# Masked attention pooling over 57 batches with hand-written semaphores: a six-deep token ring, a two-layer scoring network, and two half-ring output buffers stored by the sync queue

A Trainium2 kernel in raw Bass, reviewed for correctness before it was run.

## The reference

~~~python
import numpy as np
import jax
import jax.numpy as jnp
def _softmax(x, axis=-1):
    return jax.nn.softmax(x, axis=axis)
def _gelu(x):
    return jax.nn.gelu(x, approximate=True)
def _silu(x):
    return jax.nn.silu(x)
def _sigmoid(x):
    return jax.nn.sigmoid(x)
def _layernorm(x, axis=-1, eps=1e-05):
    m = jnp.mean(x, axis=axis, keepdims=True)
    v = jnp.var(x, axis=axis, keepdims=True)
    return (x - m) / jnp.sqrt(v + eps)
def _scatter_add(tgt, idx, src, axis=0):
    return tgt.at[idx].add(src)
def _segment_sum(src, seg, n):
    return jax.ops.segment_sum(src, seg, n)
kernel_name = 'mk_rec_standalone_d1_rec_r8_37c588'
def setup_inputs(seed: int=0):
    np.random.seed(seed)
    _w = jnp.asarray
    def _rec_inputs():
        import jax
        import jax.numpy as jnp
        _rk = jax.random.key(seed)
        r_behavior_embs = -0.000161372 + 0.999968 * jax.random.normal(jax.random.fold_in(_rk, 1), (2048, 200, 64), jnp.float32)
        r_pratical_seq_len = jax.random.randint(jax.random.fold_in(_rk, 2), (2048,), 1, 201, jnp.int32)
        return (r_behavior_embs, r_pratical_seq_len)
    r_behavior_embs, r_pratical_seq_len = _rec_inputs()
    def _L0_rec_setup():
        import jax, jax.numpy as jnp
        import numpy as np
        N, L, D, A, K = (1024, 200, 64, 5, 4)
        key = jax.random.key(seed)
        k1, k2, k3, k4, k5, k6 = jax.random.split(key, 6)
        return {'behavior_embs': jax.random.normal(k1, (N, L, D), dtype=jnp.float32), 'pratical_seq_len': jax.random.randint(k2, (N,), 1, L + 1), 'W1_w': jax.random.normal(k3, (A, D), dtype=jnp.float32) * (1.0 / np.sqrt(D)), 'W1_b': jax.random.normal(k4, (A,), dtype=jnp.float32) * 0.01, 'W2_w': jax.random.normal(k5, (K, A), dtype=jnp.float32) * (1.0 / np.sqrt(A)), 'W2_b': jax.random.normal(k6, (K,), dtype=jnp.float32) * 0.01}
    _L0_rec_all = _L0_rec_setup()
    _L0_rec_in = {k: v for k, v in _L0_rec_all.items() if k in ('W1_w', 'W1_b', 'W2_w', 'W2_b')}
    del _L0_rec_all
    return {'r_behavior_embs': r_behavior_embs, 'r_pratical_seq_len': r_pratical_seq_len, 'L0_rec_W1_w': _L0_rec_in['W1_w'], 'L0_rec_W1_b': _L0_rec_in['W1_b'], 'L0_rec_W2_w': _L0_rec_in['W2_w'], 'L0_rec_W2_b': _L0_rec_in['W2_b']}
def reference(r_behavior_embs, r_pratical_seq_len, L0_rec_W1_w, L0_rec_W1_b, L0_rec_W2_w, L0_rec_W2_b):
    import jax
    import jax.numpy as jnp
    def _L0_rec_ref(behavior_embs, pratical_seq_len, W1_w, W1_b, W2_w, W2_b):
        import jax, jax.numpy as jnp
        import numpy as np
        N, L, D, A, K = (1024, 200, 64, 5, 4)
        n, l, d = behavior_embs.shape
        valid = jnp.arange(l) < pratical_seq_len[:, None]
        h = behavior_embs
        s = jnp.tanh(jnp.einsum('nld,ad->nla', h, W1_w) + W1_b)
        s = jnp.einsum('nla,ka->nlk', s, W2_w) + W2_b
        s = jnp.where(valid[:, :, None], s, -jnp.inf)
        s = jnp.swapaxes(s, -1, -2)
        e = jnp.exp(s - jnp.max(s))
        denom = jnp.sum(e, axis=-1, keepdims=True)
        p = e / jnp.where(denom == 0, 1.0, denom)
        return jnp.einsum('nkl,nld->nkd', p, h)
    y = _L0_rec_ref(r_behavior_embs, r_pratical_seq_len, L0_rec_W1_w, L0_rec_W1_b, L0_rec_W2_w, L0_rec_W2_b)
    return y
_drawn_inputs = setup_inputs
def setup_inputs(seed=0):
    import zlib
    import numpy as np
    out = dict(_drawn_inputs(seed))
    spreads = {}
    factors = {'L0_rec_W1_b': 8.0, 'L0_rec_W2_b': 8.0}
    for name, (base, spread) in spreads.items():
        noise = np.random.default_rng([zlib.crc32(name.encode()), seed]).standard_normal(out[name].shape)
        drawn = base * np.exp(spread * noise) if base else spread * noise
        out[name] = jnp.asarray(drawn.astype(out[name].dtype))
    for name, factor in factors.items():
        out[name] = (out[name] * factor).astype(out[name].dtype)
    return out
~~~

## The kernel

A first version; none has passed the check yet.

The kernel pools 2048 sequences in batches of 36. Each batch is laid out as 120 partitions by 60 token slots, transposed on VectorE, scored by two matmul layers with a tanh between them, masked on GpSimd, exponentiated on ScalarE and pooled on TensorE. Five engines run as a software pipeline three batches deep, ordered by counting semaphores around a dynamic loop. Normalised results gather in two buffers of three batches each, so that one store group covers three batches. The final batch starts at row 2012 and overlaps its predecessor, so its store is held until the earlier one has landed.

~~~python
import concourse.bass as bass
from concourse import mybir
from contextlib import ExitStack
F32 = mybir.dt.float32
I32 = mybir.dt.int32
ALU = mybir.AluOpType
ACT = mybir.ActivationFunctionType
AX = mybir.AxisListType
N, L, D = 2048, 200, 64
A, K = 5, 4
P = 128
Q = 32
NQ = P // Q
SPAN = 40
T = L // SPAN
I = P // SPAN
PU = SPAN * I
G = 12
SLOTS = G * T
BS = G * I
NB = -(-N // BS)
LAST = N - BS
J = NQ
NJ = SLOTS // J
PAIRS = G // 2
ROWS = I * K
HB = D // Q
SH = 8
RING = 6
HALF = RING // 2
STORES = 16 * PAIRS * 2
LAG = 3
STEADY = NB - LAG
BIG = 1e30
MASK_PARTS = [6, 23, 40, NB]
assert SLOTS % J == 0 and STEADY % RING == 0 and LAST >= 0 and D == 2 * Q
C_SAMPLE = 0
C_IND = C_SAMPLE + I + 1
C_ONES = C_IND + I
C_SEL = C_ONES + 2 * ROWS
C_W1 = C_SEL + 2 * T * K
C_W2 = C_W1 + NQ
C_TOKEN = C_W2 + 2 * NQ * J * 2
C_START = C_TOKEN + T
C_EYE = C_START + 1
C_ALL = C_EYE + P
def shape_constants(np):
    c = np.zeros((P, C_ALL), np.float32)
    p = np.arange(P)
    used = p < PU
    for i in range(I):
        here = used & (p // SPAN == i)
        c[:, C_SAMPLE + i] = np.where(here, 0.0, -BIG)
        c[:, C_IND + i] = here
        for g in range(2):
            c[:, C_ONES + g * ROWS + i * K:C_ONES + g * ROWS + (i + 1) * K] = here[:, None]
    for q in range(NQ):
        c[Q * q:Q * q + Q, C_W1 + q] = 1
    row = p % Q
    for g in range(2):
        for k in range(K):
            mine = (row < 2 * ROWS) & (row // ROWS == g) & (row % K == k)
            for t in range(T):
                c[:, C_SEL + (t * 2 + g) * K + k] = mine
    for h in range(2):
        for q in range(NQ):
            for j in range(J):
                rows = slice(Q * j + A * q, Q * j + A * q + A)
                c[rows, C_W2 + (h * NQ + q) * 2 * J + (j // 2) * 4 + h * 2 + j % 2] = 1
    c[:, C_TOKEN:C_TOKEN + T] = np.arange(T) + 0.5
    c[:, C_START] = np.where(used, -T * (p % SPAN), 0)
    c[:, C_EYE:C_EYE + P] = np.eye(P)
    return c
def attention_pooling(nc, h, seq_len, w1, b1, w2, b2, consts, zeros, out):
    out_rows = out.rearrange("n k d -> (n k) d")
    def batch_of(first):
        return h[bass.ds(first, BS)].rearrange("(g i) (r t) d -> (i r) g (t d)", i=I, t=T)
    with ExitStack() as ctx:
        def sb(name, shape, dt=F32):
            return ctx.enter_context(nc.sbuf_tensor(name, shape, dt))
        def ps(name, width):
            return ctx.enter_context(nc.psum_tensor(name, [P, 512], F32))
        def sem(name):
            return ctx.enter_context(nc.semaphore(name))
        tokens = [sb(f"tokens{r}", [P, SLOTS * D]) for r in range(RING)]
        tokens_t = [sb(f"tokens_t{x}", [P, SLOTS * D]) for x in range(2)]
        hidden = [sb(f"hidden{x}", [P, NJ * Q]) for x in range(2)]
        scores = [sb(f"scores{x}", [P, J * 2 * SH * K]) for x in range(2)]
        token_mask = sb("token_mask", [P, NB * SLOTS])
        biased = sb("biased", [P, SLOTS * K])
        masked = [sb(f"masked{x}", [P, SLOTS * K + 1]) for x in range(2)]
        row_max = [sb(f"row_max{x}", [P, 1]) for x in range(2)]
        top = [sb(f"top{x}", [P, 1]) for x in range(2)]
        exp_bias = [sb(f"exp_bias{x}", [P, I + 1]) for x in range(2)]
        weights = [sb(f"weights{x}", [P, SLOTS * ROWS]) for x in range(2)]
        weights_plain = [sb(f"weights_plain{x}", [P, SLOTS * K]) for x in range(2)]
        own_sums = sb("own_sums", [P, 2 * 2 * T * K])
        denom = sb("denom", [P, 2])
        denom_safe = sb("denom_safe", [P, 2])
        inverse = [sb(f"inverse{x}", [P, 2]) for x in range(2)]
        pooled = [sb(f"pooled{x}", [P, HALF, 2 * 2 * D]) for x in range(2)]
        lengths = sb("lengths", [P, N], I32)
        left = sb("left", [P, NB * G])
        const = sb("const", [P, C_ALL])
        w1_cols = sb("w1_cols", [P, HB * A])
        w1_stat = sb("w1_stat", [P, HB * NQ * A])
        w2_cols = sb("w2_cols", [P, K])
        w2_stat = sb("w2_stat", [P, 2 * P])
        b1_rows = sb("b1_rows", [P, 1])
        b2_all = sb("b2_all", [P, K])
        layer1 = [ps(f"layer1_{x}", 512) for x in range(2)]
        layer2 = [ps(f"layer2_{x}", 512) for x in range(2)]
        sums = [ps(f"sums{x}", 512) for x in range(2)]
        denoms = [ps(f"denoms{x}", 512) for x in range(2)]
        loaded = [sem(f"loaded{r}") for r in range(RING)]
        loaded_first = [sem(f"loaded_first{j}") for j in range(J)]
        stored = [sem(f"stored{x}") for x in range(2)]
        small_loaded = sem("small_loaded")
        weights_loaded = sem("weights_loaded")
        weights2_loaded = sem("weights2_loaded")
        cleared = sem("cleared")
        left_ready = sem("left_ready")
        left_step = sem("left_step")
        stationary_ready = sem("stationary_ready")
        transposed = sem("transposed")
        layer1_done = sem("layer1_done")
        hidden_ready = sem("hidden_ready")
        layer2_done = sem("layer2_done")
        scores_ready = sem("scores_ready")
        mask_step = sem("mask_step")
        biased_ready = sem("biased_ready")
        masked_ready = sem("masked_ready")
        row_max_ready = sem("row_max_ready")
        max_spread = sem("max_spread")
        top_ready = sem("top_ready")
        exp_bias_ready = sem("exp_bias_ready")
        weights_ready = sem("weights_ready")
        denoms_done = sem("denoms_done")
        sums_done = sem("sums_done")
        own_sums_ready = sem("own_sums_ready")
        denom_step = sem("denom_step")
        inverse_ready = sem("inverse_ready")
        pooled_ready = sem("pooled_ready")
        CLEARS, SMALL, STATIONARY = 2 + 6 + 2, (2 + RING) * 16, NQ * HB + J + 1
        ind_rows = const[:, C_ONES:C_ONES + 2 * ROWS]
        stationary1 = w1_stat[:, :].rearrange("p (b m) -> p b m", b=HB)
        stationary2 = w2_stat[:, :].rearrange("p (h m) -> p h m", h=2)
        def after(eng, s, count):
            if not isinstance(count, int) or count > 0:
                eng.wait_ge(s, count)
        def steps(eng, work, end):
            for n in range(LAG):
                work(n, n % RING, n // RING)
            with eng.Fori(0, STEADY // RING) as i:
                for u in range(LAG, LAG + RING):
                    work(i * RING + u, u % RING, i + u // RING)
            for n in range(NB, end):
                work(n, n % RING, n // RING)
        block = ctx.enter_context(nc.Block())
        @block.sync
        def _(sp):
            def load(r, first):
                sp.dma_start(tokens[r][0:PU, :].rearrange("p (g n) -> p g n", g=G),
                             batch_of(first)).then_inc(loaded[r], 16)
            def store(b, half, slot, n, first):
                sp.wait_ge(pooled_ready, b + 1)
                dst = out_rows[bass.ds(first * K, n * BS * K)].rearrange(
                    "(s c g r) d -> c g r s d", s=n, c=PAIRS, g=2)
                for pair in range(PAIRS):
                    c, region = pair % NQ, pair // NQ
                    for g in range(2):
                        src = pooled[half][Q * c + g * ROWS:Q * c + (g + 1) * ROWS, slot:slot + n,
                                           (2 * region + g) * D:(2 * region + g + 1) * D]
                        sp.dma_start(dst[pair, g], src).then_inc(stored[half], 16)
            for b in range(RING):
                if b:
                    load(b, b * BS)
                else:
                    for j in range(J):
                        g = G // J
                        sp.dma_start(tokens[0][0:PU, j * NJ * D:(j + 1) * NJ * D].rearrange("p (g n) -> p g n", g=g),
                                     batch_of(0)[:, j * g:(j + 1) * g, :]).then_inc(loaded_first[j], 16)
            with sp.Fori(0, NB // RING - 1) as i:
                for u in range(RING):
                    sp.wait_ge(sums_done, i * RING + (u + 1))
                    load(u, (i * RING + (RING + u)) * BS)
                    if u % HALF == HALF - 1:
                        store(i * RING + u, u // HALF, 0, HALF, (i * RING + (u - HALF + 1)) * BS)
            for b in range(NB // RING * RING, NB):
                sp.wait_ge(sums_done, b - RING + 1)
                load(b % RING, min(b * BS, LAST))
            store(NB - RING - 1, 1, 0, HALF, (NB - RING - HALF) * BS)
            store(NB - HALF - 1, 1, 0, HALF, (NB - 2 * HALF) * BS)
            store(NB - 2, 0, 0, HALF - 1, (NB - HALF) * BS)
            sp.wait_ge(stored[0], STORES * (NB // RING + 1))
            store(NB - 1, 0, HALF - 1, 1, LAST)
            sp.wait_ge(stored[0], STORES * (NB // RING + 2))
            sp.wait_ge(stored[1], STORES * (NB // RING))
        @block.gpsimd
        def _(pool):
            pool.wait_ge(cleared, 2)
            with nc.allow_non_contiguous_dma(reason="a few weights"):
                for j in range(J):
                    at = slice(Q * j, Q * j + NQ * A)
                    for k in range(K):
                        pool.dma_start(w2_cols[at, k:k + 1], w2[k:k + 1, :].to_broadcast([NQ, A]).unsqueeze(2)
                                       ).then_inc(weights2_loaded, 16)
            pool.wait_ge(weights_loaded, 16 * STATIONARY)
            pool.wait_ge(left_ready, 1)
            def make_mask(first, end):
                pairs = (end - first) * PAIRS
                cols = token_mask[:, first * SLOTS:end * SLOTS]
                nc.gpsimd.tensor_tensor(
                    cols.rearrange("p (c t g) -> p c t g", c=pairs, t=T),
                    left[:, first * G:end * G].rearrange("p (c g) -> p c g", g=2).unsqueeze(2).to_broadcast(
                        [P, pairs, T, 2]),
                    const[:, C_TOKEN:C_TOKEN + T].unsqueeze(1).unsqueeze(3).to_broadcast([P, pairs, T, 2]),
                    ALU.subtract).then_inc(mask_step, 1)
                made.append(end)
                pool.wait_ge(mask_step, 2 * len(made) - 1)
                nc.gpsimd.tensor_scalar(cols, cols, 0.0, 2 * BIG, ALU.min, ALU.mult).then_inc(mask_step, 1)
            made = []
            make_mask(0, MASK_PARTS[0])
            pool.wait_ge(mask_step, 2)
            def mask_scores(b, r, turn):
                x = r % 2
                pool.wait_ge(scores_ready, b + 1)
                nc.gpsimd.tensor_tensor(
                    biased[:, :].rearrange("p (h s k) -> p h s k", h=J // 2, k=K),
                    scores[x][:, :].rearrange("p (h s k) -> p h s k", h=J // 2, k=K)[:, :, 0:2 * NJ, :],
                    b2_all[:, :].unsqueeze(1).unsqueeze(1).to_broadcast([P, J // 2, 2 * NJ, K]), ALU.add
                ).then_inc(biased_ready, 1)
                pool.wait_ge(biased_ready, b + 1)
                after(pool, weights_ready, b - 1)
                nc.gpsimd.tensor_tensor(
                    masked[x][:, 0:SLOTS * K].rearrange("p (s k) -> p s k", k=K),
                    biased[:, :].rearrange("p (s k) -> p s k", k=K),
                    token_mask[:, bass.ds(b * SLOTS, SLOTS)].unsqueeze(2).to_broadcast([P, SLOTS, K]), ALU.add
                ).then_inc(masked_ready, 1)
                pool.wait_ge(top_ready, b + 1)
                nc.gpsimd.tensor_tensor(exp_bias[x][:, :], const[:, C_SAMPLE:C_SAMPLE + I + 1],
                                        top[x][:, 0:1].to_broadcast([P, I + 1]),
                                        ALU.subtract).then_inc(exp_bias_ready, 1)
                if isinstance(b, int) and b + 1 < len(MASK_PARTS):
                    make_mask(MASK_PARTS[b], MASK_PARTS[b + 1])
                    if b + 2 == len(MASK_PARTS):
                        pool.wait_ge(mask_step, 2 * len(MASK_PARTS))
            steps(pool, mask_scores, NB)
        @block.vector
        def _(dve):
            nc.vector.memset(w2_cols[:, :], 0.0).then_inc(cleared, 1)
            nc.vector.memset(b1_rows[:, :], 0.0).then_inc(cleared, 1)
            for banks, width in ((layer1, NJ * Q), (sums, 4 * D), (denoms, 4 * T * K)):
                for bank in banks:
                    nc.vector.memset(bank[:, 0:width], 0.0).then_inc(cleared, 1)
            for x in range(2):
                nc.vector.memset(masked[x][:, SLOTS * K:], -BIG / 10).then_inc(cleared, 1)
            dve.wait_ge(cleared, CLEARS)
            dve.wait_ge(small_loaded, SMALL)
            whole = (NB - 1) * G
            for part, (at, n, first) in enumerate(((0, whole, 0), (whole, G, LAST))):
                for i in range(I):
                    cols = lengths[:, first + i:first + i + I * (n - 1) + 1:I]
                    ind = const[:, C_IND + i:C_IND + i + 1]
                    if i:
                        dve.wait_ge(left_step, part * I + i)
                        ins = nc.vector.scalar_tensor_tensor(left[:, at:at + n], cols, ind, left[:, at:at + n],
                                                             ALU.mult, ALU.add)
                    else:
                        ins = nc.vector.tensor_scalar(left[:, at:at + n], cols, ind, const[:, C_START:C_START + 1],
                                                      ALU.mult, ALU.add)
                    ins.then_inc(left_step, 1)
            dve.wait_ge(left_step, 2 * I)
            dve.wait_ge(weights_loaded, 16 * STATIONARY)
            dve.wait_ge(weights2_loaded, 16 * J * K)
            nc.vector.tensor_tensor(
                w1_stat[:, :].rearrange("p (b q a) -> p b q a", b=HB, q=NQ),
                w1_cols[:, :].rearrange("p (b a) -> p b a", b=HB).unsqueeze(2).to_broadcast([P, HB, NQ, A]),
                const[:, C_W1:C_W1 + NQ].unsqueeze(1).unsqueeze(3).to_broadcast([P, HB, NQ, A]),
                ALU.mult).then_inc(stationary_ready, 1)
            places = 2 * NQ * J * 2
            nc.vector.tensor_tensor(
                w2_stat[:, :].rearrange("p (m k) -> p m k", k=K),
                w2_cols[:, :].unsqueeze(1).to_broadcast([P, places, K]),
                const[:, C_W2:C_W2 + places].unsqueeze(2).to_broadcast([P, places, K]),
                ALU.mult).then_inc(stationary_ready, 1)
            nc.vector.memset(denom[:, :], 0.0).then_inc(left_ready, 1)
            def transpose_tokens(b, r, j):
                cols = slice(j * NJ * D, (j + 1) * NJ * D)
                nc.vector.transpose(tokens_t[r % 2][:, cols], tokens[r][:, cols]).then_inc(transposed, 1)
            def step(n, r, turn):
                x = r % 2
                tr = not isinstance(n, int) or n < NB
                sc = not isinstance(n, int) or 2 <= n < NB + 2
                dn = not isinstance(n, int) or 3 <= n
                y = (r + 1) % 2
                if sc:
                    dve.wait_ge(layer2_done, n - 1)
                    after(dve, masked_ready, n - 3)
                    nc.vector.transpose(
                        scores[x][:, :].rearrange("p (m s k) -> p s m k", m=J, s=SH),
                        layer2[x][:, 0:SH * Q].rearrange("p (s m k) -> p s m k", s=SH, m=J)).then_inc(scores_ready, 1)
                if tr:
                    if isinstance(n, int) and n == 0:
                        dve.wait_ge(loaded_first[0], 16)
                    else:
                        dve.wait_ge(loaded[r], turn * 16 if r == 0 else turn * 16 + 16)
                    after(dve, layer1_done, n - 1)
                    transpose_tokens(n, r, 0)
                    if isinstance(n, int) and n == 0:
                        dve.wait_ge(loaded_first[1], 16)
                    transpose_tokens(n, r, 1)
                if sc:
                    dve.wait_ge(masked_ready, n - 1)
                    nc.vector.reduce_max(row_max[x][:, :], masked[x][:, :], AX.X).then_inc(row_max_ready, 1)
                if dn:
                    dve.wait_ge(denoms_done, n - 2)
                    nc.vector.tensor_tensor(
                        own_sums[:, :].rearrange("p (r s) -> p r s", r=2),
                        denoms[y][:, 0:4 * T * K].rearrange("p (r s) -> p r s", r=2),
                        const[:, C_SEL:C_SEL + 2 * T * K].unsqueeze(1).to_broadcast([P, 2, 2 * T * K]),
                        ALU.mult).then_inc(own_sums_ready, 1)
                if tr:
                    if isinstance(n, int) and n == 0:
                        dve.wait_ge(loaded_first[2], 16)
                    transpose_tokens(n, r, 2)
                if dn:
                    dve.wait_ge(own_sums_ready, n - 2)
                    nc.vector.reduce_sum(denom[:, :], own_sums[:, :].rearrange("p (r s) -> p r s", r=2),
                                         AX.X).then_inc(denom_step, 1)
                if tr:
                    if isinstance(n, int) and n == 0:
                        dve.wait_ge(loaded_first[3], 16)
                    transpose_tokens(n, r, 3)
                if sc:
                    dve.wait_ge(max_spread, n - 1)
                    nc.vector.reduce_max(top[x][:, :], layer2[x][:, SH * Q:SH * Q + P], AX.X).then_inc(top_ready, 1)
                if dn:
                    dve.wait_ge(denom_step, 2 * n - 5)
                    nc.vector.scalar_tensor_tensor(denom_safe[:, :], denom[:, :], 0.0, denom[:, :],
                                                   ALU.is_equal, ALU.add).then_inc(denom_step, 1)
                    dve.wait_ge(denom_step, 2 * n - 4)
                    after(dve, pooled_ready, n - 3)
                    nc.vector.reciprocal(inverse[y][:, :], denom_safe[:, :]).then_inc(inverse_ready, 1)
            steps(dve, step, NB + LAG)
        @block.tensor
        def _(pe):
            def step(n, r, turn):
                x = r % 2
                layers = not isinstance(n, int) or n < NB
                summed = not isinstance(n, int) or n >= 2
                if layers:
                    after(pe, hidden_ready, n - 1)
                    for j in range(J):
                        half = tokens_t[x][:, j // 2 * 2 * NJ * D:(j // 2 + 1) * 2 * NJ * D].rearrange(
                            "p (c g t b r) -> p g b c t r", g=2, t=T, b=HB, r=Q)
                        if j % 2 == 0:
                            pe.wait_ge(transposed, n * J + (j + 2))
                        for b in range(HB):
                            rhs = half[:, j % 2, b]
                            last = nc.tensor.matmul(layer1[x][Q * j:Q * j + NQ * A, 0:NJ * Q], stationary1[:, b, :], rhs,
                                                    start=(b == 0), stop=(b == HB - 1), tile_position=(0, Q * j))
                    last.then_inc(layer1_done, 1)
                if summed:
                    buf = tokens[(r - 2) % RING][:, :].rearrange("p (c g t d) -> p c g t d", c=PAIRS, g=2, t=T)
                    w = weights[x][:, :].rearrange("p (c t m) -> p c t m", c=PAIRS, t=T)
                    plain = weights_plain[x][:, :].rearrange("p (c s) -> p c s", c=PAIRS)
                    pe.wait_ge(weights_ready, n - 1)
                    after(pe, own_sums_ready, n - 3)
                    for c in range(NQ):
                        regions = 2 if c + NQ < PAIRS else 1
                        last = nc.tensor.matmul(denoms[x][Q * c:Q * c + 2 * ROWS, 0:regions * 2 * T * K], ind_rows,
                                                plain[:, c:c + NQ * (regions - 1) + 1:NQ, :],
                                                start=True, stop=True, tile_position=(0, Q * c))
                    last.then_inc(denoms_done, 1)
                    after(pe, pooled_ready, n - 3)
                    for region, pairs in ((0, NQ), (1, PAIRS - NQ)):
                        for t in range(T):
                            for c in range(pairs):
                                pair = region * NQ + c
                                last = nc.tensor.matmul(
                                    sums[x][Q * c:Q * c + 2 * ROWS, region * 2 * D:(region + 1) * 2 * D],
                                    w[:, pair, t, :], buf[:, pair, :, t, :],
                                    start=(t == 0), stop=(t == T - 1), tile_position=(0, Q * c))
                    last.then_inc(sums_done, 1)
                if not isinstance(n, int) or 1 <= n < NB + 1:
                    pe.wait_ge(row_max_ready, n)
                    nc.tensor.transpose(layer2[1 - x][:, SH * Q:SH * Q + P], row_max[1 - x][:, 0:1].to_broadcast([P, P]),
                                        const[:, C_EYE:C_EYE + P]).then_inc(max_spread, 1)
                if layers:
                    pe.wait_ge(hidden_ready, n + 1)
                    after(pe, top_ready, n - 1)
                    for half, n_slots in ((0, SH), (1, NJ - SH)):
                        last = nc.tensor.matmul(layer2[x][:, 0:n_slots * Q], stationary2[:, half, :],
                                                hidden[x][:, half * SH * Q:(half * SH + n_slots) * Q],
                                                start=(half == 0), stop=(half == 1))
                    last.then_inc(layer2_done, 1)
            pe.wait_ge(stationary_ready, 2)
            pe.wait_ge(cleared, CLEARS)
            steps(pe, step, NB + 2)
        @block.scalar
        def _(act):
            act.dma_start(const[:, :], consts).then_inc(small_loaded, 16)
            for r in range(RING):
                act.dma_start(tokens[r][PU:P, :], zeros).then_inc(small_loaded, 16)
            act.dma_start(lengths[:, :], seq_len.unsqueeze(0).to_broadcast([P, N])).then_inc(small_loaded, 16)
            with nc.allow_non_contiguous_dma(reason="a few weights"):
                act.wait_ge(cleared, 2)
                for q in range(NQ):
                    for b in range(HB):
                        act.dma_start(w1_cols[Q * q:Q * q + Q, b * A:(b + 1) * A],
                                      w1[:, b * Q:(b + 1) * Q].rearrange("a c -> c a")).then_inc(weights_loaded, 16)
                for j in range(J):
                    act.dma_start(b1_rows[Q * j:Q * j + NQ * A, :], b1.unsqueeze(0).to_broadcast([NQ, A]).unsqueeze(2)
                                  ).then_inc(weights_loaded, 16)
                act.dma_start(b2_all[:, :], b2.unsqueeze(0).to_broadcast([P, K])).then_inc(weights_loaded, 16)
            act.wait_ge(weights_loaded, 16 * STATIONARY)
            def step(n, r, turn):
                x, y = r % 2, (r + 1) % 2
                if not isinstance(n, int) or 1 <= n < NB + 1:
                    act.wait_ge(layer1_done, n)
                    after(act, layer2_done, n - 2)
                    nc.scalar.activation(hidden[y][:, :], layer1[y][:, 0:NJ * Q], ACT.Tanh,
                                         bias=b1_rows[:, 0:1]).then_inc(hidden_ready, 1)
                if not isinstance(n, int) or 2 <= n < NB + 2:
                    act.wait_ge(exp_bias_ready, n - 1)
                    after(act, sums_done, n - 3)
                    source = masked[x][:, 0:SLOTS * K].rearrange("p (s k) -> p s k", k=K)
                    for i in range(I):
                        nc.scalar.activation(
                            weights[x][:, :].rearrange("p (s i k) -> p s i k", i=I, k=K)[:, :, i, :],
                            source, ACT.Exp, bias=exp_bias[x][:, i:i + 1])
                    nc.scalar.activation(weights_plain[x][:, :], masked[x][:, 0:SLOTS * K], ACT.Exp,
                                         bias=exp_bias[x][:, I:I + 1]).then_inc(weights_ready, 1)
                if not isinstance(n, int) or 3 <= n:
                    act.wait_ge(sums_done, n - 2)
                    act.wait_ge(inverse_ready, n - 2)
                    half, slot = (r - LAG) % RING // HALF, (r - LAG) % HALF
                    after(act, stored[half], (turn - (1 if r < LAG else 0)) * STORES)
                    for region in range(2):
                        ins = nc.scalar.activation(pooled[half][:, slot, region * 2 * D:(region + 1) * 2 * D],
                                                   sums[y][:, region * 2 * D:(region + 1) * 2 * D], ACT.Copy,
                                                   scale=inverse[y][:, region:region + 1])
                    ins.then_inc(pooled_ready, 1)
            steps(act, step, NB + LAG)
_INS = ["r_behavior_embs", "r_pratical_seq_len", "L0_rec_W1_w", "L0_rec_W1_b", "L0_rec_W2_w", "L0_rec_W2_b"]
def kernel(**inputs):
    import numpy as _np
    import concourse.bacc as _bacc
    from concourse import mybir as _mybir
    from concourse.bass_utils import run_bass_kernel_spmd as _run
    nc = _bacc.Bacc("TRN2", target_bir_lowering=False, num_devices=1)
    arrays = {f"in_{name}_dram": _np.ascontiguousarray(inputs[name]) for name in _INS}
    arrays["in_consts_dram"] = shape_constants(_np)
    arrays["in_zeros_dram"] = _np.zeros((P - PU, SLOTS * D), _np.float32)
    args = [nc.dram_tensor(name, a.shape, _mybir.dt.from_np(a.dtype), kind="ExternalInput").ap()
            for name, a in arrays.items()]
    args.append(nc.dram_tensor("out_0_dram", (N, K, D), F32, kind="ExternalOutput").ap())
    attention_pooling(nc, *args)
    r = _run(nc, [arrays], core_ids=[0])
    return r.results[0]["out_0_dram"]
~~~

## The check

The check is the build for the chip, then a run in the instruction-level simulator with its race detector on. The run must end, and the outputs must be finite and agree with the reference within bounds. The ways it can end:

A. it passes
B. a data race: two accesses to the same memory (SBUF, PSUM or DRAM) that nothing orders, a PSUM bank conflict among them
C. a semaphore race: a wait that different increments can meet, or an increment or clear that is not ordered with a wait and can change what the wait sees
D. deadlock or hang: instructions wait on each other for ever, whether the build finds the cycle, the simulator stops, or the run times out
E. NaN or inf turns up in an output or on the way
F. wrong values: finite, but they differ from the reference by more than the check allows
G. a read of memory that was never written or still holds another tile's data, or an access out of bounds
H. the build refuses the kernel: no space, an operand or instruction that the hardware rules do not allow, or a check of the builder such as low-precision accumulation
I. the chip stops the program with an error

## The review, before the run

Sizes: `NB` = 57, `LAST` = 2012, `STEADY` = 54, `STORES` = 192. SBUF use is about 172 KB per partition and PSUM uses exactly eight banks.

**Checked and found safe**
- Startup: `SMALL` covers 8 DMAs and `STATIONARY` covers 13. `left_step` reaches 6. `loaded[0]` starts one turn late, matched by `turn * 16 if r == 0`.
- Layouts: layer 2 rows are (j//2, h, j%2, k) within each quadrant. After the block transpose the slots read (pair, t, g), which matches `token_mask`, `weights` and `C_SEL`. The store picks the diagonal g blocks.
- PSUM: `layer1` is guarded by `hidden_ready`, `layer2` by `top_ready`, `denoms` by `own_sums_ready` and `sums` by `pooled_ready`. Accumulation groups open together lie in different quadrants. Region 1 opens only after region 0 has closed.
- Unwritten PSUM partitions are cleared first, and a zero `denom` becomes 1.
- Reuse of `masked`, `exp_bias`, `top`, `row_max` and `weights` is ordered through `weights_ready`, `masked_ready` and `sums_done`.
- Token ring: a reload waits until that batch's `sums_done`. The tail loads 54, 55 and 56 wait for 49, 50 and 51.
- Numerics: the max is per batch rather than global, which softmax tolerates. Masks of -1e30 or below underflow cleanly.

**Output buffers (least trusted)**
ScalarE puts batch b in half `(r - LAG) % RING // HALF`, which is (b % 6) // 3. The loop stores agree: `store(i * RING + u, u // HALF, ...)` sends u = 2 from half 0 and u = 5 from half 1. `Fori(0, 8)` covers batches 0 to 47, so each half gets 8 store groups, or 1536 counts.

The tail begins with `store(NB - RING - 1, 1, 0, HALF, (NB - RING - HALF) * BS)`. That is batches 48 to 50. Since 48 % 6 = 0, ScalarE wrote them to `pooled[0]`, yet the store reads `pooled[1]` and increments `stored[1]`. The next line stores 51 to 53 from half 1, which is correct. The closing waits confirm the mismatch. `STORES * (NB // RING + 1)` on `stored[0]` expects ten groups before the last store, while the code supplies nine. `stored[1]` receives ten where nine are expected.

Consequences in order of time:
1. The misdirected DMAs wait only for `pooled_ready` ≥ 51. They read all three slots of `pooled[1]`.
2. At n = 54 (r = 0, turn = 9) ScalarE writes batch 51 into `pooled[1]`, slot 0. Its guard is `stored[1]` ≥ 8 × 192 = 1536, which the loop stores alone satisfy. Nothing makes it wait for the DMAs that are reading that slot. Steps 55 and 56 repeat this for slots 1 and 2.
3. The same wait can be met by a mixture of counts from the group ending at batch 47 and from the misdirected group. SP never waits for the former to finish before issuing the latter. The Trainium skill's page "DMA: Bandwidth & Descriptors" warns about two in-flight DMAs sharing a semaphore in this way.
4. At n = 57 (r = 3, turn = 9) ScalarE needs `stored[0]` ≥ 1728 before writing batch 54. The count stays at 1536. SP then waits for `pooled_ready` ≥ 56 in `store(NB - 2, ...)`, so the two block each other for ever.
5. Rows for batches 48 to 50 would also carry another batch's data.

Failure is certain; only which symptom is reported first is open. The unordered read and write come three pipeline steps before the hang, so an ordering-based detector should stop there. If the DMAs finish within the step and the detector credits their counts to the n = 54 wait, the hang shows first. A strict semaphore check could report the ambiguous wait instead.

A 2%, B 46%, C 16%, D 29%, E 1%, F 2%, G 1%, H 2%, I 1%

Forecast: B.

## The result

The version failed with a semaphore race.

~~~text
SemaphoreRace: Activation (I-1443) waits for semaphore $111 stored1 >= 1536, which can be met by SP (I-212) (incremented it to 1360), SP (I-217) (incremented it to 1376), SP (I-222) (incremented it to 1392), SP (I-227) (incremented it to 1408), SP (I-232) (incremented it to 1424), SP (I-237) (incremented it to 1440), SP (I-242) (incremented it to 1456), SP (I-247) (incremented it to 1472), SP (I-252) (incremented it to 1488), SP (I-257) (incremented it to 1504), SP (I-262) (incremented it to 1520), SP (I-267) (incremented it to 1536) and also by SP (I-267) (incremented it to 1536), SP (I-277) (incremented it to 1552), SP (I-278) (incremented it to 1568), SP (I-279) (incremented it to 1584), SP (I-280) (incremented it to 1600), SP (I-281) (incremented it to 1616), SP (I-282) (incremented it to 1632), SP (I-283) (incremented it to 1648), SP (I-284) (incremented it to 1664), SP (I-285) (incremented it to 1680), SP (I-286) (incremented it to 1696), SP (I-287) (incremented it to 1712): on hardware the wait may pass after either.
~~~

## The repair

A later version passed the same check. Against the failing version:

~~~diff
--- before.py
+++ after.py
@@ -189,7 +189,7 @@
             for b in range(NB // RING * RING, NB):
                 sp.wait_ge(sums_done, b - RING + 1)
                 load(b % RING, min(b * BS, LAST))
-            store(NB - RING - 1, 1, 0, HALF, (NB - RING - HALF) * BS)
+            store(NB - RING - 1, 0, 0, HALF, (NB - RING - HALF) * BS)
             store(NB - HALF - 1, 1, 0, HALF, (NB - 2 * HALF) * BS)
             store(NB - 2, 0, 0, HALF - 1, (NB - HALF) * BS)
             sp.wait_ge(stored[0], STORES * (NB // RING + 1))
~~~

## Why

**The fault**

It is one argument in SP's tail: `store(NB - RING - 1, 1, 0, HALF, (NB - RING - HALF) * BS)`. The call stores batches 48 to 50. ScalarE places batch b in half (b % 6) // 3, and 48 % 6 = 0, so those batches are in `pooled[0]`. The call reads `pooled[1]` and counts on `stored[1]`.

**How the message comes about**

1. Each store call issues `PAIRS` × 2 = 12 DMAs of 16, so it adds `STORES` = 192. SP's loop runs `NB // RING - 1` = 8 trips and stores half 1 once per trip. Seven trips leave `stored[1]` at 1344 and the eighth adds 1360 to 1536. Those are the twelve values of the message's first list, so I-212 to I-267 stand there for trip i = 7.
2. SP then waits only on `sums_done` for the tail loads, and on `pooled_ready` ≥ 51 inside the misdirected call. It does not wait on `stored[1]`. Twelve more increments, 1552 to 1728, can be in flight beside the eighth group.
3. ScalarE's guard is `after(act, stored[half], (turn - (1 if r < LAG else 0)) * STORES)`. At n = 54, 55 and 56 it has r = 0, 1, 2 and turn = 9, so it asks for `stored[1]` ≥ 8 × 192 = 1536. The step at n = 53 raised `pooled_ready` to 51, so the misdirected DMAs may be issued before any of these waits.
4. From 1344 the wait needs any twelve increments. The first list is the whole eighth group. The second is I-267 plus eleven from the tail (1552 to 1712), also twelve. The second set meets the wait without the counts of eleven of the stores of batches 45 to 47.

**What else the same line would do (not run)**

- Output rows of batches 48 to 50 would receive the contents of `pooled[1]`, which belong to other batches.
- At n = 57 ScalarE needs `stored[0]` ≥ 9 × 192 = 1728, but only the eight loop groups, 1536, have been counted. In SP's code the two half-1 tail stores come first and add nothing to `stored[0]`. Next comes `store(NB - 2, 0, 0, HALF - 1, (NB - HALF) * BS)`, which would add to it but first waits for `pooled_ready` ≥ 56. The count stands at 54, and ScalarE's n = 57 step, which would raise it, is the one that is waiting. Neither side could go on.

**The repair**

The one changed argument, 1 to 0, cures the cause.

- The call now reads the half that ScalarE wrote and counts on `stored[0]`, which reaches 1728 for n = 57.
- The first `stored[1]` group after the loop is now the one for batches 51 to 53. It waits for `pooled_ready` ≥ 54, which rises only after ScalarE has passed its waits at n = 54 to 56. Those waits can then be met by the eight loop groups alone.
- The closing waits agree with the new counts: ten and then eleven groups on `stored[0]`, nine on `stored[1]`. They needed no change, and neither did any line of the other engines.

The repaired version passed the same check.

**Not settled**

Several points stay open: which of the three waits I-1443 is, why the second list keeps I-267, and whether the checker would also have reported the overlapping read and write of `pooled[1]`. The message says the wait "can be met" two ways; it does not show that the early pass, by the second set, happened in the run.

## On a chip

Yes. By the code, ScalarE and SP would wait on each other for ever at n = 57 whatever the timing. The Trainium skill's page "DMA: Bandwidth & Descriptors" also says that when two DMAs in flight share a semaphore, the later one's engine completions can meet a wait meant for the earlier one, so ScalarE could overwrite `pooled[1]` during a store; no chip run is shown.

## The review in hindsight

The review named the faulty line, the wrong half, the missing group on `stored[0]` and the ambiguous wait, but it chose B where the result is C. Its item 3, "The same wait can be met by a mixture of counts from the group ending at batch 47 and from the misdirected group", is in substance the tool's message.

The step that cost the letter is "The unordered read and write come three pipeline steps before the hang, so an ordering-based detector should stop there." It compared the memory conflict with the hang only. The review then allowed that a strict semaphore check could report the ambiguous wait instead, but it did not work out which of the two comes first, and C received 16%.

The code gives the order in which ScalarE meets the two. In ScalarE's step, `after(act, stored[half], ...)` stands before the `nc.scalar.activation(pooled[half]...` that makes the conflicting write. At n = 54 ScalarE reaches the ambiguous wait first, and the write of item 2 happens only once that wait has passed. Placing the two in program order would have favoured C over B.

The decisive step for the cause was comparing (b % 6) // 3 with each tail call's half and then checking the closing waits' group counts.

## What to carry to other kernels

When a loop's rotation over buffers is written out by hand in a tail, recompute the buffer index of each tail call from the producer's formula, and add up the increments per semaphore against the final waits. For each wait on a shared DMA semaphore, ask which later DMAs may already be in flight when it is reached; if any can add to the count, and nothing made its issuer wait, directly or through another engine, for the earlier ones to finish before issuing it, the wait does not prove that the earlier ones are done. When one wrong index causes several symptoms, compare their places in the engine's own program too: the engine reaches the guarding wait before the access it guards.
